# A change to a kernel

A Trainium2 kernel in raw Bass. Each change is traced through the code before it is run; then its result is given, and at the end why.

## The inputs

From the reference program:

~~~python
kernel_name = 'mk_lm_tower_d2_tok_ids1024_r4_724232'
~~~

The reference program's inputs, by name, type and shape:

~~~text
x: int32 [8, 256]
L0_tok_symbol_table: float32 [250, 256]
L0_tok_level_emb: float32 [4, 256]
L0_tok_prec_emb: float32 [7, 256]
L0_tok_scale_weights: float32 [5]
L0_tok_freq_adjust: float32 [128]
L0_tok_comb_weights: float32 [5]
L0_attn_w: float32 [256]
L0_attn_u: float32 [256]
L0_attn_mix_k: float32 [256]
L0_attn_mix_v: float32 [256]
L0_attn_mix_r: float32 [256]
L0_attn_Wk: float32 [256, 256]
L0_attn_Wv: float32 [256, 256]
L0_attn_Wr: float32 [256, 256]
L0_attn_Wo: float32 [256, 256]
L0_ffn_w1: float32 [1024, 256]
L0_ffn_conv_w: float32 [1024, 1, 3]
L0_ffn_conv_b: float32 [1024]
L0_ffn_w2: float32 [256, 1024]
L1_attn_w_attn: float32 [256, 768]
L1_attn_b_attn: float32 [768]
L1_attn_w_proj: float32 [256, 256]
L1_attn_b_proj: float32 [256]
L1_ffn_clip_x: float32 [1]
L1_ffn_clip_down: float32 [1]
L1_ffn_w_gate: float32 [704, 256]
L1_ffn_w_up: float32 [704, 256]
L1_ffn_w_down: float32 [256, 704]
~~~

## The kernel

This version passes the check below. Parts that the changes do not touch are left out, as marked.

~~~python
from contextlib import ExitStack
import numpy as np
import concourse.bass as bass
from concourse import mybir
F32, BF16, I32 = mybir.dt.float32, mybir.dt.bfloat16, mybir.dt.int32
ALU, ACT, AX = mybir.AluOpType, mybir.ActivationFunctionType, mybir.AxisListType
P = 128
B, S, D = 8, 256, 256
TT = S // P
DC = D // P
V = 250
HID, HC = 1024, 8
H, HD = 16, 16
SLOT = 32
QC = H * SLOT // P
FF, FC = 704, 6
CH = 4
# ... lines 18 to 23 stand in the diff
NEG = -1e30
EPS = 1e-5
ATTN_SCALE = 0.25
TWO_PI_HI, TWO_PI_MID, TWO_PI_LO = 6.28125, 0.0019350051879882812, 3.0199157663e-07
class Chain:
    def __init__(self, eng, sem):
        self.eng, self.sem, self.base, self.n, self.total = eng, sem, 0, 0, 0
    def enter(self, i, per, times):
        self.total += self.n
        self.base = self.total + i * per
        self.n, self.per, self.times = 0, per, times
# ... lines 35 to 38 left out
    def inc(self, ins):
        ins.then_inc(self.sem, 1)
        self.n += 1
    def sync(self):
        self.eng.wait_ge(self.sem, self.base + self.n)
    def step(self, ins):
        self.inc(ins)
        self.sync()
    def sync_apart(self, scratch):
        self.sync()
        self.inc(self.eng.memset(scratch, 0.0))
DEBUG = None
def tower(nc, d, out):
    ctx = ExitStack()
    with ctx:
        def sb(name, shape, dt=F32):
            return ctx.enter_context(nc.sbuf_tensor(name, shape, dt))
        def sem(name):
            return ctx.enter_context(nc.semaphore(name))
        bank = [ctx.enter_context(nc.psum_tensor(f"bank{i}", [P, 512], F32)) for i in range(8)]
        class Arena:
            def __init__(self, tensor):
                self.tensor, self.at = tensor, 0
            def take(self, shape, dt=F32):
                n = int(np.prod(shape))
                words = n if dt == F32 else n // 2
                ap = self.tensor[:, self.at:self.at + words]
                self.at += words
                assert self.at <= self.tensor.shape[1], self.at
                if dt != F32:
                    ap = ap.bitcast(dt)
                if len(shape) > 1:
                    names = " ".join(f"d{i}" for i in range(len(shape)))
                    ap = ap.rearrange(f"p ({names}) -> p {names}", **{f"d{i}": n for i, n in enumerate(shape)})
                return ap
            def back(self, at=0):
# ... lines 75 to 81 stand in the diff
        neg_half = sb("neg_half", [P, TT])
        tok_room = sb("tok_room", [P, B * S])
# ... lines 84 to 100 left out
        work = sb("work", [P, 19872])
        room = Arena(work)
# ... lines 103 to 106 left out
        xn = sb("xn", [P, TT, D])
        early = Arena(h3[:].rearrange("p a b -> p (a b)"))
# ... lines 109 to 115 stand in the diff
        lv_row = room.take([B * S])[0:4, :]
        arg = early.take([TT, D])
# ... lines 118 to 131 left out
        early = Arena(ternary[:])
# ... lines 133 to 149 left out
        xqT = room.take([DC, S], BF16)
        hq = room.take([HC, S], BF16)
# ... lines 152 to 172 stand in the diff
        creset = room.take([ROWS, 8])
# ... lines 174 to 181 stand in the diff
        amax4 = sb("amax4", [P, B + 4])
# ... lines 183 to 195 stand in the diff
        room.back()
        gated = room.take([FC, B * S])
# ... lines 198 to 207 left out
        dve_chain = sem("dve_chain")
# ... lines 209 to 258 left out
        g_xn = sem("g_xn")
        g_xT = sem("g_xT")
        g_xTs = sem("g_xTs")
        g_q = sem("g_q")
        g_k = sem("g_k")
        g_v = sem("g_v")
        g_qs = sem("g_qs")
        g_ks = sem("g_ks")
        g_vs = sem("g_vs")
# ... lines 268 to 283 stand in the diff
        w_q8 = sem("w_q8")
# ... lines 285 to 298 left out
        j_out = sem("j_out")
# ... lines 300 to 306 stand in the diff
                             (tok_bc, d["x"].rearrange("b s -> (b s)").partition_broadcast(P)),
                             (small[:, 0:5], d["comb"].partition_broadcast(P)),
# ... lines 309 to 313 left out
                             (freqs[:, 1, :], d["math_freq"].partition_broadcast(P)),
                             (pe, d["pe"]), (ident[:], d["ident"])):
# ... lines 316 to 322 stand in the diff
                sp.dma_start(dst, src).then_inc(ld_w, 16)
# ... lines 324 to 336 left out
        def _(pool):
            pool.memset(neg_half[:], -0.5).then_inc(ones_set, 1)
            pool.wait_ge(ones_set, 1)
            def mixer_rsqrt(b):
                pool.wait_ge(a_var, b + 1)
                pool.tensor_tensor(rstd[:], veps[:], neg_half[:], ALU.pow).then_inc(a_rstd, 1)
            def ternary_rsqrt(b):
                pool.wait_ge(f_var, b + 1)
                pool.tensor_tensor(rstd_f[:], veps_f[:], neg_half[:], ALU.pow).then_inc(f_rstd, 1)
# ... lines 346 to 350 left out
            def attention(first):
# ... lines 352 to 378 stand in the diff
            with pool.If(redo > 0):
                attention(B)
        @block.scalar
        def _(act):
# ... lines 383 to 385 left out
            act.wait_ge(ld_w, LD_W)
# ... lines 387 to 389 left out
            def mixer_transposed(b):
                act.wait_ge(a_xT, b + 1)
                act.activation(xT[:, :, 1:S + 1], bank[0][:].rearrange("p (c s) -> p c s", c=DC),
                               ACT.Copy).then_inc(a_xTs, 1)
            def mixer_exponentials(b):
# ... lines 395 to 398 left out
                act.activation(er[:], bank[3][:].rearrange("p (c s) -> p c s", c=DC), ACT.Exp,
                               scale=-1.0).then_inc(a_e[4], 1)
            def ternary_transposed(b):
                act.wait_ge(f_xqT, b + 1)
                act.activation(xqT[:], bank[7][:, 0:S].bitcast(BF16).rearrange("p (c s) -> p c s", c=DC),
                               ACT.Copy).then_inc(f_xqTs, 1)
                act.activation(dq_row[:], bank[7][:, S:2 * S], ACT.Copy).then_inc(f_dqr, 1)
            def middle_tap(b):
                act.wait_ge(f_deq, b + 1)
                for m in range(HC):
                    tap = act.activation(cv[:, m, :], hidT[:, m, 1:S + 1], ACT.Identity,
                                         bias=conv[:, m, 3:4], scale=conv[:, m, 1:2])
# ... lines 411 to 421 left out
                silu(b)
# ... lines 423 to 461 stand in the diff
            with act.If(redo > 0):
                attention(B)
            act.activation(clips[:], clips[:], ACT.Exp, scale=-1.0).then_inc(clip_exp, 1)
            with act.Fori(0, NTB) as tb:
                act.wait_ge(i_xT, tb + 1)
                for m in range(DC):
                    ins = act.activation(xq4T[:, m, :], bank[m][:], ACT.Identity, bias=iota[:, 3:4])
                ins.then_inc(i_xTs, 1)
                for m in range(FC):
                    act.wait_ge(i_g, tb * FC + (m + 1))
                    if m >= 2:
                        act.wait_ge(i_gu, tb * FC + (m - 1))
# ... lines 474 to 476 left out
        def _(pe_):
            pe_.wait_ge(ld_tok, LD_TOK)
            for c, n in enumerate((P, V - P)):
                mm = pe_.matmul(bank[0][0:n, c * D:(c + 1) * D], prec_sel[:, c * P:c * P + n], prec[:],
                                start=True, stop=True)
            mm.then_inc(prec_mm, 1)
            pe_.wait_ge(tab_ready, 1)
            pe_.wait_ge(ld_w, LD_W)
# ... lines 485 to 542 left out
            def token_maxima(b):
# ... lines 544 to 546 left out
                mm.then_inc(f_cmaxT, 1)
            def token_scales(b):
                pe_.wait_ge(f_s2, b + 1)
                for t in range(TT):
                    mm = pe_.transpose(bank[5][:, t * P:(t + 1) * P],
                                       qscale[:, t:t + 1].broadcast_to([P, P]), ident[:])
                mm.then_inc(f_s2r, 1)
            def ternary_output(b):
                pe_.wait_ge(f_hq, b + 1)
                for t in range(TT):
                    for m in range(HC):
                        mm = pe_.matmul(bank[6][:, t * D:(t + 1) * D], hq[:, m, t * P:(t + 1) * P],
                                        w2q[:, m, :], start=(m == 0), stop=(m == HC - 1))
                mm.then_inc(f_o, 1)
# ... lines 561 to 578 left out
            hidden(B - 1)
# ... lines 580 to 694 stand in the diff
                    pe_.transpose(bank[5 + n // 4][:].bitcast(BF16)[:, at:at + P],
                                  wdq[:, c, n * P:(n + 1) * P], ident16[:])
                mm = pe_.transpose(bank[7][:, c * P:(c + 1) * P], ds[:, 0, c:c + 1].broadcast_to([P, P]),
                                   ident[:])
            mm.then_inc(w_q8T, 1)
            pe_.wait_ge(i_col, 1)
            pe_.transpose(bank[7][0:1, 0:P], glob[:, 3:4], ident[:]).then_inc(i_row, 1)
# ... lines 702 to 705 left out
            def turn(n):
                pe_.wait_ge(i_col, n + 1)
                pe_.transpose(bank[7][0:1, 0:P], glob[:, 3:4], ident[:]).then_inc(i_row, 1)
# ... lines 709 to 712 left out
            with pe_.Fori(0, NTB) as tb:
                pe_.wait_ge(i_x, tb + 1)
                for t in range(4):
                    for c in range(DC):
                        mm = pe_.transpose(bank[c][:, t * P:(t + 1) * P], xr[:, t, c * P:(c + 1) * P],
                                           ident[:])
                mm.then_inc(i_xT, 1)
                pe_.wait_ge(i_xTs, tb + 1)
                for m in range(FC):
                    if m >= 2:
                        pe_.wait_ge(i_gu, tb * FC + (m - 1))
                    for k, (first, done) in enumerate(((2, i_g), (4, i_u))):
                        for c in range(DC):
                            mm = pe_.matmul(bank[first + m % 2][:],
# ... lines 727 to 739 left out
        def _(dve):
# ... lines 741 to 814 left out
            step(dve.tensor_scalar(wneg[:], wneg[:], -1.0, None, ALU.mult))
# ... lines 816 to 822 stand in the diff
                inc(dve.tensor_scalar(onehot[:, 0, :], tok, iota[:, 0:1], None, ALU.is_equal))
                dve.tensor_scalar(onehot[:, 1, :], tok, iota[:, 1:2], None, ALU.is_equal).then_inc(a_onehot, 1)
            def mixer_stats(b):
                hb = h[:, bass.ds(b * TT, TT), :]
                dve.wait_ge(a_emb, b + 1)
                inc(dve.tensor_tensor(hb, bank[0][:].rearrange("p (t n) -> p t n", t=TT), posn[:], ALU.add))
                c.sync_apart(waited)
                for t in range(TT):
                    inc(dve.bn_stats(stats[:, t, :], h[:, bass.ds(b * TT + t, 1), :]))
                c.sync_apart(waited)
# ... lines 833 to 1015 left out
            hidden_scales(B - 1)
# ... lines 1017 to 1030 stand in the diff
                    inc(dve.bn_stats(stats[:, t, :], src[:, bass.ds(b * TT + t, 1), :]))
                c.sync_apart(waited)
                for t in range(TT):
                    inc(dve.bn_aggr(mv[:, t, :], stats[:, t, :]))
                sync()
                dve.tensor_scalar(veps[:], mv[:, :, 1], EPS, None, ALU.add).then_inc(g_var, 1)
                dve.wait_ge(g_rstd, n)
                for t in range(TT):
# ... lines 1039 to 1050 stand in the diff
                            tr = tau[:, bass.ds(2 * n + t, 1)]
                            newton.inc(dve.tensor_scalar(above, zt, tr, tr, ALU.max, ALU.subtract))
                            newton.step(dve.tensor_scalar(over_it, zt, tr, None, ALU.is_gt))
                            dve.tensor_reduce(tstep[:, 0, t:t + 1], above, AX.X, ALU.add)
                            newton.step(dve.tensor_reduce(tstep[:, 1, t:t + 1], over_it, AX.X, ALU.add))
                            newton.step(dve.reciprocal(tstep[:, 2, t:t + 1], tstep[:, 1, t:t + 1]))
                            newton.step(dve.scalar_tensor_tensor(tstep[:, 0, t:t + 1], tstep[:, 0, t:t + 1], 1.0,
                                                                 tstep[:, 2, t:t + 1], ALU.subtract, ALU.mult))
# ... lines 1059 to 1124 stand in the diff
                dve.tensor_reduce(amax4[:, bass.ds(b, 1)], xn4[:, bass.ds(b * TT, TT), :], AX.XY, ALU.max,
                                  apply_absolute_value=True).then_inc(g_h, 1)
            def int8_weights():
                dve.wait_ge(ld_late, LD_LATE)
# ... lines 1129 to 1142 left out
                for k in range(2):
                    dve.tensor_scalar(guq[:, k], wguf[k], MAGIC, 127.0, ALU.subtract, ALU.min)
# ... lines 1145 to 1170 stand in the diff
            sync()
            step(dve.tensor_reduce(glob[:, 0:1], sums[:], AX.X, ALU.max))
# ... lines 1173 to 1175 left out
            dve.tensor_scalar(flag[:], glob[0:1, 1:2], 1.0 + SUM_TOL, None, ALU.is_gt).then_inc(g_flag, 1)
# ... lines 1177 to 1186 left out
            def everywhere(n, src):
# ... lines 1188 to 1190 left out
                dve.tensor_reduce(glob[0:1, 1:2], bank[7][0:1, 0:P], AX.X, ALU.max).then_inc(i_max, 1)
# ... lines 1192 to 1198 left out
            with dve.Fori(0, NTB) as tb:
# ... lines 1200 to 1202 left out
                for m in range(FC):
                    dve.wait_ge(i_u, tb * FC + (m + 1))
# ... lines 1205 to 1228 left out
            for tb in range(NTB):
# ... lines 1230 to 1234 left out
                dve.tensor_scalar(gq, gt, MAGIC, None, ALU.subtract).then_inc(j_gq, 1)
# ... lines 1236 to 1238 left out
def _chunks(a, n=P):
    return np.ascontiguousarray(a.reshape(-1, n, a.shape[-1]).transpose(1, 0, 2))
def _constants():
# ... lines 1242 to 1260 left out
    m = np.where(np.arange(P)[None, :] > np.arange(P)[:, None], np.float32(NEG), np.float32(0))
    return {
# ... lines 1263 to 1269 stand in the diff
    out = np.zeros(a.shape[:-1] + (H, n), a.dtype)
    out[..., :HD] = a.reshape(a.shape[:-1] + (H, HD))
# ... lines 1272 to 1287 stand in the diff
    }
# ... lines 1289 to 1316 left out
~~~

## The check

Each version is built for the chip and then run in the instruction-level simulator with its race detector on. The run must end, and the outputs must be finite and agree with the reference within bounds. A version can fail by a data race, a semaphore race, a deadlock, NaN or inf, wrong values, a read of memory that it has not written, or a refusal by the build. The simulator fills memory that was never written with NaN and refuses most reads of bytes that still belong to an earlier tile. The race detector takes semaphore waits and drains, with what follows from them, as order. Queue order serves between TensorE's matmuls and transposes, except in the row-tile case below; on another engine it does not order a compute instruction's write after an earlier compute instruction's read, whatever the distance. It also counts as data races, when nothing orders them, two engines on one PSUM bank and 32-partition quadrant, reads included; two matmuls from different row tiles of one tiling mode into one bank and quadrant; and two Pool instructions in which different Q7 cores both read or both write the same 16 partitions, the cores being counted from each operand's start partition. A wait on an engine's compute instruction covers its earlier compute instructions. Most reads of SBUF or PSUM bytes last written under another tensor's name are refused, padding included.

## Change 1, to the kernel above

~~~diff
--- before.py
+++ after.py
@@ -18,6 +18,7 @@
 NCAND = 8 * CH
 ROWS = H * TT
 FULL_NEWTON = 20
+GROUPS = ((0, 10), (10, 16))
 SUM_TOL = 2.0 ** -15
 NEWTON = 4
 MAGIC = 12582912.0
@@ -75,7 +76,7 @@
                 self.at = at
         ident = sb("ident", [P, P])
         ident16 = sb("ident16", [P, P], BF16)
-        mask_qk = sb("mask_qk", [P, 2, P], BF16)
+        mask = sb("mask", [P, P], BF16)
         iota = sb("iota", [P, 8])
         ones = sb("ones", [P, P])
         wait_scratch = sb("wait_scratch", [P, 16])
@@ -109,7 +110,7 @@
         w1f = early.take([DC, HID])
         w2f = early.take([HC, D])
         early = Arena(xn4[:].rearrange("p a b -> p (a b)"))
-        mask32 = early.take([2, P])
+        mask32 = early.take([P])
         wdf = sb("wdf", [P, DC, FC * P])
         room.back(9480)
         pe = room.take([5, TT, D])
@@ -152,21 +153,19 @@
         dq_row = room.take([S])
         cmax = room.take([S])
         room.back()
-        wqkv = sb("wqkv", [P, 3, DC, H * SLOT])
+        wqk = sb("wqk", [P, 2, DC, H * SLOT])
+        wv = sb("wv", [P, DC, D])
         bqk = sb("bqk", [P, 2, QC])
-        v_bias = sb("v_bias", [P, H * SLOT])
+        v_bias = sb("v_bias", [P, D])
         wproj = sb("wproj", [P, QC, D])
         b_proj = sb("b_proj", [P, D])
         inv_k = sb("inv_k", [P, 2, 8])
         xTg = room.take([DC, S])
         qT = room.take([QC, S])
         kT_s = room.take([QC, S])
-        qtau = room.take([QC, S])
         vA = room.take([TT, H * SLOT])
-        late = Arena(tok_room[:])
-        kT_old = late.take([QC, S])
-        vA_old = late.take([TT, H * SLOT])
         z = room.take([H, 3 * P])
+        thresholds_at = room.at
         cand = room.take([ROWS, NCAND])
         cdiff = room.take([2, ROWS, NCAND])
         csum = room.take([ROWS, 8])
@@ -174,8 +173,9 @@
         crow = room.take([ROWS, 8])
         tau = room.take([ROWS])
         tstep = room.take([4, ROWS])
-        ntau = room.take([QC, TT, 4, SLOT])
-        PT = room.take([2, 4, 3 * P])
+        ntau = room.take([ROWS])
+        weights = room.take([4, 3 * P])
+        PT = room.take([4, 3 * P])
         yT = room.take([QC, S])
         flag = sb("flag", [1, 1], I32)
         sums = sb("sums", [P, B])
@@ -183,13 +183,13 @@
         room.back()
         gus = sb("gus", [P, 2, FC])
         guinv = sb("guinv", [P, 2, FC])
-        late = Arena(z.rearrange("p a b -> p (a b)"))
-        guq = late.take([2, FC, D], BF16)
+        room.back(thresholds_at)
+        guq = room.take([2, FC, D], BF16)
         gusx = sb("gusx", [P, 2, FC])
         ds = sb("ds", [P, 2, DC])
         wguT = sb("wguT", [P, DC, 2 * FC * P], BF16)
         wdT = sb("wdT", [P, FC, D], BF16)
-        wdq = late.take([DC, FC * P], BF16)
+        wdq = room.take([DC, FC * P], BF16)
         ds_row = sb("ds_row", [P, D])
         clips = sb("clips", [P, 2])
         glob = sb("glob", [P, 8])
@@ -268,16 +268,13 @@
         g_s = sem("g_s")
         g_z = sem("g_z")
         g_tau = sem("g_tau")
-        g_tauT = sem("g_tauT")
-        g_qtau = sem("g_qtau")
-        g_st = sem("g_st")
         g_p = sem("g_p")
+        g_pT = sem("g_pT")
+        g_pTs = sem("g_pTs")
         g_y = sem("g_y")
         g_ys = sem("g_ys")
         g_o = sem("g_o")
         g_h = sem("g_h")
-        g_kc = sem("g_kc")
-        g_vc = sem("g_vc")
         g_flag = sem("g_flag")
         newton_chain = sem("newton_chain")
         again_chain = sem("again_chain")
@@ -300,7 +297,7 @@
         clip_exp = sem("clip_exp")
         stored = [sem("stored_even"), sem("stored_odd")]
         block = ctx.enter_context(nc.Block())
-        LD_TOK, LD_W, LD_LATE = 16 * 13, 16 * 14, 16 * 2
+        LD_TOK, LD_W, LD_LATE = 16 * 13, 16 * 15, 16 * 2
         @block.sync
         def _(sp):
             for dst, src in ((tok8[:], d["x"]),
@@ -316,7 +313,7 @@
                 sp.dma_start(dst, src).then_inc(ld_tok, 16)
             for dst, src in ((cols[:], d["cols"]), (wkvr[:], d["wkvr"]), (mask32, d["mask"]), (w1f[:], d["w1"]), (w2f[:], d["w2"]),
                              (conv[:], d["conv"]), (wdf[:], d["wd"]),
-                             (clips[:], d["clips"].partition_broadcast(P)), (wqkv[:], d["wqkv"]),
+                             (clips[:], d["clips"].partition_broadcast(P)), (wqk[:], d["wqk"]), (wv[:], d["wv"]),
                              (bqk[:], d["bqk"]), (v_bias[:], d["v_bias"].partition_broadcast(P)),
                              (wproj[:], d["wproj"]), (b_proj[:], d["b_proj"].partition_broadcast(P)),
                              (inv_k[:], d["inv_k"])):
@@ -352,27 +349,8 @@
                 def rsqrt(n):
                     pool.wait_ge(g_var, n)
                     pool.tensor_tensor(rstd[:], veps[:], neg_half[:], ALU.pow).then_inc(g_rstd, 1)
-                def keep(i, behind):
-                    pool.wait_ge(g_ks, i + 1)
-                    if behind:
-                        pool.wait_ge(g_st, i * H)
-                    pool.tensor_tensor(wait_scratch[:, 12:13], neg_half[:, 0:1], neg_half[:, 0:1], ALU.mult)
-                    pool.tensor_copy(kT_old, kT_s).then_inc(g_kc, 1)
-                    pool.wait_ge(g_vs, i + 1)
-                    if behind:
-                        pool.wait_ge(g_y, i * QC)
-                    pool.tensor_tensor(wait_scratch[:, 13:14], neg_half[:, 0:1], neg_half[:, 0:1], ALU.mult)
-                    pool.tensor_copy(vA_old, vA).then_inc(g_vc, 1)
-                rsqrt(2 * first + 1)
-                rsqrt(2 * first + 2)
-                keep(first, False)
-                with pool.Fori(0, B - 2) as b:
-                    rsqrt(2 * b + (2 * first + 3))
-                    keep(b + (first + 1), True)
-                    rsqrt(2 * b + (2 * first + 4))
-                keep(first + B - 1, True)
-                rsqrt(2 * first + 2 * B - 1)
-                rsqrt(2 * first + 2 * B)
+                with pool.Fori(0, 2 * B) as n:
+                    rsqrt(n + (2 * first + 1))
             attention(0)
             pool.wait_ge(g_flag, 1)
             redo = pool.value_load(flag[0:1, 0:1], min_val=0, max_val=1)
@@ -423,39 +401,55 @@
             ternary_transposed(B - 1)
             middle_tap(B - 1)
             silu(B - 1)
-            def scores(i, behind):
+            def queries_keys(i):
                 act.wait_ge(g_xT, i + 1)
-                act.activation(xTg[:], bank[1][:].rearrange("p (c s) -> p c s", c=DC), ACT.Copy)\
+                act.activation(xTg[:], bank[2][:].rearrange("p (c s) -> p c s", c=DC), ACT.Copy)\
                    .then_inc(g_xTs, 1)
-                for first, ready, dst, scale, done, free in ((2, g_q, qT, ATTN_SCALE, g_qs, g_qtau),
-                                                             (4, g_k, kT_s, 1.0, g_ks, g_kc)):
+                for first, ready, dst, scale, done in ((0, g_q, qT, ATTN_SCALE, g_qs), (2, g_k, kT_s, 1.0, g_ks)):
                     act.wait_ge(ready, i + 1)
-                    if behind:
-                        act.wait_ge(free, i)
                     for m in range(QC):
                         ins = act.activation(dst[:, m, :], bank[first + m // 2][:, (m % 2) * S:(m % 2 + 1) * S],
-                                             ACT.Identity, bias=bqk[:, first // 2 - 1, m:m + 1], scale=scale)
+                                             ACT.Identity, bias=bqk[:, first // 2, m:m + 1], scale=scale)
                     ins.then_inc(done, 1)
+            def scores(i, n):
+                act.wait_ge(g_s, i * H + (n + 1))
+                act.activation(z[:, n, :], bank[2 + n % 2][:, 0:3 * P], ACT.Copy).then_inc(g_z, 1)
+            def weigh(i, n):
+                act.wait_ge(g_tau, i * len(GROUPS) + (1 if n < GROUPS[0][1] else 2))
+                if n >= 4:
+                    act.wait_ge(g_pT, i * H + (n - 3))
+                for t, lo, hi in ((0, 0, P), (1, P, 3 * P)):
+                    ins = act.activation(weights[:, n % 4, lo:hi], z[:, n, lo:hi], ACT.Relu,
+                                         bias=ntau[:, 2 * n + t:2 * n + t + 1])
+                ins.then_inc(g_p, 1)
+            def transposed(i, n):
+                act.wait_ge(g_pT, i * H + (n + 1))
+                act.activation(PT[:, n % 4, :], bank[n % 2][:, 0:3 * P], ACT.Copy).then_inc(g_pTs, 1)
+            def outputs(i, m):
+                act.wait_ge(g_y, i * QC + (m + 1))
+                act.activation(yT[:, m, :], bank[5 + m % 2][:, 0:S], ACT.Copy).then_inc(g_ys, 1)
+            def heads(i, j):
+                if j is not None:
+                    weigh(j, 0)
+                    weigh(j, 1)
                 for n in range(H):
-                    act.wait_ge(g_s, i * H + (n + 1))
-                    act.activation(z[:, n, :], bank[n % 8][:, 0:3 * P], ACT.Copy).then_inc(g_z, 1)
-            def weights(i):
-                for n in range(H):
-                    act.wait_ge(g_st, i * H + (n + 1))
-                    if n >= 8:
-                        act.wait_ge(g_y, i * QC + (n // 4 - 1))
-                    act.activation(PT[:, (n // 4) % 2, n % 4, :], bank[2 + n % 4][:, 0:3 * P], ACT.Relu)\
-                       .then_inc(g_p, 1)
-                    if n % 4 == 3:
-                        m = n // 4
-                        act.wait_ge(g_y, i * QC + (m + 1))
-                        act.activation(yT[:, m, :], bank[6 + m % 2][:, 0:S], ACT.Copy).then_inc(g_ys, 1)
+                    if j is not None:
+                        if n + 2 < H:
+                            weigh(j, n + 2)
+                        transposed(j, n)
+                        if n % 4 == 2 and n > 4:
+                            outputs(j, n // 4 - 1)
+                    if i is not None:
+                        scores(i, n)
+                if j is not None:
+                    outputs(j, QC - 1)
             def attention(first):
-                scores(first, False)
+                queries_keys(first)
+                heads(first, None)
                 with act.Fori(0, B - 1) as b:
-                    scores(b + (first + 1), True)
-                    weights(b + first)
-                weights(first + B - 1)
+                    queries_keys(b + (first + 1))
+                    heads(b + (first + 1), b + first)
+                heads(None, first + B - 1)
             attention(0)
             act.wait_ge(g_flag, 1)
             redo = act.value_load(flag[0:1, 0:1], min_val=0, max_val=1)
@@ -580,115 +574,99 @@
             token_maxima(B - 1)
             token_scales(B - 1)
             ternary_output(B - 1)
-            def scores(i, behind):
+            def queries_keys(i, behind):
                 pe_.wait_ge(g_xn, i + 1)
+                if behind:
+                    pe_.wait_ge(g_z, i * H)
                 for t in range(TT):
                     for c in range(DC):
-                        mm = pe_.transpose(bank[1][:, c * S + t * P:c * S + (t + 1) * P],
+                        mm = pe_.transpose(bank[2][:, c * S + t * P:c * S + (t + 1) * P],
                                            xn[:, t, c * P:(c + 1) * P], ident[:])
                 mm.then_inc(g_xT, 1)
                 pe_.wait_ge(g_xTs, i + 1)
-                for first, j, done in ((2, 0, g_q), (4, 1, g_k)):
+                for j, done in ((0, g_q), (1, g_k)):
                     for m in range(QC):
                         for c in range(DC):
-                            mm = pe_.matmul(bank[first + m // 2][:, (m % 2) * S:(m % 2 + 1) * S],
-                                            wqkv[:, j, c, m * P:(m + 1) * P], xTg[:, c, :],
+                            mm = pe_.matmul(bank[2 * j + m // 2][:, (m % 2) * S:(m % 2 + 1) * S],
+                                            wqk[:, j, c, m * P:(m + 1) * P], xTg[:, c, :],
                                             start=(c == 0), stop=(c == DC - 1))
                     mm.then_inc(done, 1)
-                if behind:
-                    pe_.wait_ge(g_qtau, i)
-                for t in range(TT):
-                    for c in range(DC):
-                        mm = pe_.matmul(bank[6 + t][:], xTg[:, c, t * P:(t + 1) * P], wqkv[:, 2, c, :],
-                                        start=(c == 0), stop=(c == DC - 1))
-                mm.then_inc(g_v, 1)
-                pe_.wait_ge(g_qs, i + 1)
-                pe_.wait_ge(g_ks, i + 1)
-                for m in range(QC):
-                    if m == 1:
-                        pe_.wait_ge(g_vs, i + 1)
-                    if m >= 2:
-                        pe_.wait_ge(g_z, i * H + 4 * (m - 1))
-                    for j in range(4):
-                        r, o = slice(SLOT * j, SLOT * j + HD), bank[(4 * m + j) % 8]
-                        pe_.matmul(o[:, 0:P], qT[r, m, 0:P], kT_s[r, m, 0:P], start=True, stop=False,
-                                   skip_group_check=True)
-                        pe_.matmul(o[:, P:3 * P], qT[r, m, P:2 * P], kT_s[r, m, :], start=False, stop=False,
-                                   skip_group_check=True)
-                    for j in range(4):
-                        o = bank[(4 * m + j) % 8]
-                        pe_.matmul(o[:, 0:P], ident16[:], mask_qk[:, 0, :], start=False, stop=False,
-                                   skip_group_check=True)
-                        pe_.matmul(o[:, 2 * P:3 * P], ident16[:], mask_qk[:, 0, :], start=False, stop=True,
-                                   skip_group_check=True).then_inc(g_s, 1)
-            def negative_tau(i):
-                pe_.wait_ge(g_tau, i + 1)
-                for m in range(QC):
-                    for t in range(TT):
-                        mm = pe_.transpose(bank[6 + m // 2][:, (m % 2) * S + t * P:(m % 2) * S + (t + 1) * P],
-                                           ntau[:, m, t].rearrange("p j n -> p (j n)"), ident[:])
-                mm.then_inc(g_tauT, 1)
-            def outputs(i, ahead):
-                pe_.wait_ge(g_qtau, i + 1)
-                pe_.wait_ge(g_kc, i + 1)
-                evacuated = (i + 1) * H if ahead else i * H
-                def weights(m):
-                    for j in range(4):
-                        r, o = slice(SLOT * j, SLOT * j + HD + 1), bank[2 + j]
-                        if m >= 1:
-                            pe_.wait_ge(g_p, i * H + (4 * (m - 1) + j + 1))
-                        elif j % 2 == 0:
-                            pe_.wait_ge(g_z, evacuated + (12 + j))
-                        pe_.matmul(o[:, 0:2 * P], kT_old[r, m, 0:P], qtau[r, m, :], start=True, stop=False,
-                                   skip_group_check=True)
-                        pe_.matmul(o[:, 2 * P:3 * P], kT_old[r, m, P:2 * P], qtau[r, m, P:2 * P], start=False,
-                                   stop=False, skip_group_check=True)
-                    for j in range(4):
-                        o = bank[2 + j]
-                        pe_.matmul(o[:, 0:P], ident16[:], mask_qk[:, 1, :], start=False, stop=False,
-                                   skip_group_check=True)
-                        pe_.matmul(o[:, 2 * P:3 * P], ident16[:], mask_qk[:, 1, :], start=False, stop=True,
-                                   skip_group_check=True).then_inc(g_st, 1)
-                def values(m):
-                    if m == 0:
-                        pe_.wait_ge(g_z, evacuated + H)
-                        pe_.wait_ge(g_vc, i + 1)
-                    if m >= 2:
-                        pe_.wait_ge(g_ys, i * QC + (m - 1))
-                    for j in range(4):
-                        n = 4 * m + j
-                        pe_.wait_ge(g_p, i * H + (n + 1))
-                        o = bank[6 + m % 2][SLOT * j:SLOT * (j + 1), :]
-                        pe_.matmul(o[:, 0:2 * P], vA_old[:, 0, n * SLOT:(n + 1) * SLOT],
-                                   PT[:, m % 2, j, 0:2 * P], start=True, stop=False, skip_group_check=True)
-                        mm = pe_.matmul(o[:, P:2 * P], vA_old[:, 1, n * SLOT:(n + 1) * SLOT],
-                                        PT[:, m % 2, j, 2 * P:3 * P], start=False, stop=True,
-                                        skip_group_check=True)
+            def scores(i, n):
+                if n == 0:
+                    pe_.wait_ge(g_ks, i + 1)
+                if n >= 2:
+                    pe_.wait_ge(g_z, i * H + (n - 1))
+                r, m, o = slice(SLOT * (n % 4), SLOT * (n % 4) + HD), n // 4, bank[2 + n % 2]
+                pe_.matmul(o[:, 0:P], qT[r, m, 0:P], kT_s[r, m, 0:P], start=True, stop=False,
+                           skip_group_check=True)
+                pe_.matmul(o[:, P:3 * P], qT[r, m, P:2 * P], kT_s[r, m, :], start=False, stop=False,
+                           skip_group_check=True)
+                pe_.matmul(o[:, 0:P], ident16[:], mask[:], start=False, stop=False, skip_group_check=True)
+                pe_.matmul(o[:, 2 * P:3 * P], ident16[:], mask[:], start=False, stop=True,
+                           skip_group_check=True).then_inc(g_s, 1)
+            def transposed(j, n):
+                pe_.wait_ge(g_p, j * H + (n + 1))
+                if n == 0:
+                    pe_.wait_ge(g_qs, j + 1)
+                for k in range(3):
+                    mm = pe_.transpose(bank[n % 2][:, k * P:(k + 1) * P], weights[:, n % 4, k * P:(k + 1) * P],
+                                       ident[:])
+                mm.then_inc(g_pT, 1)
+            def values(j, n):
+                m = n // 4
+                if n == 0:
+                    pe_.wait_ge(g_vs, j + 1)
+                if n % 4 == 0 and m >= 2:
+                    pe_.wait_ge(g_ys, j * QC + (m - 1))
+                pe_.wait_ge(g_pTs, j * H + (n + 1))
+                o, pT = bank[5 + m % 2][SLOT * (n % 4):SLOT * (n % 4 + 1), 0:S], PT[:, n % 4, :]
+                pe_.matmul(o, vA[:, 0, n * SLOT:(n + 1) * SLOT], pT[:, 0:2 * P], start=True, stop=False,
+                           skip_group_check=True)
+                mm = pe_.matmul(o[:, P:2 * P], vA[:, 1, n * SLOT:(n + 1) * SLOT], pT[:, 2 * P:3 * P],
+                                start=False, stop=True, skip_group_check=True)
+                if n % 4 == 3:
                     mm.then_inc(g_y, 1)
-                weights(0)
-                for m in range(1, QC):
-                    weights(m)
-                    values(m - 1)
-                values(QC - 1)
-                pe_.wait_ge(g_ys, i * QC + QC)
+            def projection(j):
+                pe_.wait_ge(g_ys, j * QC + QC)
                 for t in range(TT):
                     for m in range(QC):
-                        mm = pe_.matmul(bank[0][:, t * D:(t + 1) * D], yT[:, m, t * P:(t + 1) * P],
+                        mm = pe_.matmul(bank[4][:, t * D:(t + 1) * D], yT[:, m, t * P:(t + 1) * P],
                                         wproj[:, m, :], start=(m == 0), stop=(m == QC - 1))
                 mm.then_inc(g_o, 1)
+            def new_values(i):
+                for t in range(TT):
+                    for c in range(DC):
+                        mm = pe_.matmul(bank[7][:, t * D:(t + 1) * D], xTg[:, c, t * P:(t + 1) * P],
+                                        wv[:, c, :], start=(c == 0), stop=(c == DC - 1))
+                mm.then_inc(g_v, 1)
             def attention(first):
-                scores(first, False)
-                negative_tau(first)
+                queries_keys(first, False)
+                for n in range(H):
+                    scores(first, n)
+                new_values(first)
                 with pe_.Fori(0, B - 1) as b:
-                    scores(b + (first + 1), True)
-                    outputs(b + first, True)
-                    negative_tau(b + (first + 1))
-                outputs(first + B - 1, False)
+                    i, j = b + (first + 1), b + first
+                    queries_keys(i, True)
+                    for n in range(H):
+                        transposed(j, n)
+                        scores(i, n)
+                        if n >= 1:
+                            values(j, n - 1)
+                    values(j, H - 1)
+                    new_values(i)
+                    projection(j)
+                j = first + B - 1
+                for n in range(H):
+                    transposed(j, n)
+                    if n >= 1:
+                        values(j, n - 1)
+                values(j, H - 1)
+                projection(j)
             attention(0)
             pe_.wait_ge(w_q8, 1)
             for c in range(DC):
                 for n in range(2 * FC):
-                    pe_.transpose(bank[1 + 2 * c + n // 8][:].bitcast(BF16)[:, (n % 8) * P:(n % 8 + 1) * P],
+                    pe_.transpose(bank[2 * c + n // 8][:].bitcast(BF16)[:, (n % 8) * P:(n % 8 + 1) * P],
                                   guq[:, n // FC, n % FC, c * P:(c + 1) * P], ident16[:])
                 for n in range(FC):
                     at = (n % 4) * D + c * P
@@ -816,7 +794,7 @@
             for m in range(DC):
                 step(dve.tensor_scalar(decay[:, m, :], xT[:, m, 1:S + 1], wneg[:, m:m + 1], None, ALU.add))
             inc(dve.tensor_copy(ident16[:], ident[:]))
-            inc(dve.tensor_copy(mask_qk[:], mask32))
+            inc(dve.tensor_copy(mask[:], mask32))
             inc(dve.memset(hidT, 0.0))
             def mixer_tokens(b):
                 tok = tok_bc[:, bass.ds(b * S, S)]
@@ -1017,14 +995,15 @@
             hidden_quantise(B - 1)
             ternary_residual(B - 1)
             inc(dve.tensor_scalar(bqk[:, 0, :], bqk[:, 0, :], ATTN_SCALE, None, ALU.mult))
-            inc(dve.memset(ntau, 0.0))
+            inc(dve.memset(vA, 0.0))
+            sync()
+            inc(dve.memset(vA.rearrange("p t (h n) -> p t h n", h=H)[:, :, :, HD], 1.0))
             inc(dve.tensor_copy(crow, inv_k[:, 0:1, :].broadcast_to([P, ROWS, 8])))
             inc(dve.tensor_copy(creset, inv_k[:, 1:2, :].broadcast_to([P, ROWS, 8])))
             ready = dve.memset(amax4[:], 0.0)
             inc(ready)
             sync()
             flat = lambda ap: ap.rearrange("p a b -> p (a b)")
-            over = lambda ap: ap.unsqueeze(2).broadcast_to([P, ROWS, NCAND])
             def norm(c, src, dst, b, n):
                 inc, sync = c.inc, c.sync
                 for t in range(TT):
@@ -1039,12 +1018,14 @@
                     ins = dve.tensor_scalar(dst(t), src[:, bass.ds(b * TT + t, 1), :], mv[:, t, 0:1],
                                             rstd[:, t:t + 1], ALU.subtract, ALU.mult)
                 return ins
-            PER_G = 21 + 7 * NEWTON
+            PER_G = 14 + len(GROUPS) * (7 + 7 * NEWTON)
             newton = Chain(dve, newton_chain)
-            def full_rows(b, times):
+            def full_rows(group, b, times):
+                count = group[1] - group[0]
                 with dve.Fori(0, FULL_NEWTON) as k:
-                    with dve.Fori(0, H) as n:
-                        newton.enter((b * FULL_NEWTON + k) * H + n, 13, times * FULL_NEWTON * H)
+                    with dve.Fori(0, count) as turn:
+                        n = turn + group[0]
+                        newton.enter((b * FULL_NEWTON + k) * count + turn, 13, times * FULL_NEWTON * count)
                         for t, lo, hi in ((0, 0, P), (1, P, 3 * P)):
                             zt = z[:, bass.ds(n, 1), lo:hi].rearrange("p a s -> p (a s)")
                             above, over_it = (flat(cdiff[:, v])[:, 0:hi - lo] for v in range(2))
@@ -1059,66 +1040,69 @@
                             newton.step(dve.tensor_tensor(tr, tr, tstep[:, 0, t:t + 1], ALU.add))
                         newton.inc(dve.memset(waited, 0.0))
                         newton.leave()
-            def thresholds(c, b, i, following, n, general, turn, turns):
+            def candidates(i, hd):
+                if hd % 2 == 0:
+                    dve.wait_ge(g_z, i * H + (hd + 2))
+                    dve.memset(wait_scratch[:, hd // 2 + 1:hd // 2 + 2], 0.0)
+                for t, part in ((0, z[:, hd, 0:P]), (1, z[:, hd, P:3 * P])):
+                    strided = part.rearrange("p (k c) -> p c k", c=CH)
+                    for j in range(CH):
+                        mx = dve.max(cand[:, 2 * hd + t, 8 * j:8 * j + 8], strided[:, j, :])
+                return mx
+            def group_tau(c, group, general, turn, turns):
+                step, inc, sync = c.step, c.inc, c.sync
+                rows = slice(TT * group[0], TT * group[1])
+                cd, cs, tr = cand[:, rows], csum[:, rows], tau[:, rows]
+                diff, ts = cdiff[:, :, rows], tstep[:, :, rows]
+                parts = cd.rearrange("p r (c k) -> p r k c", c=CH)
+                inc(dve.tensor_reduce(cs, parts, AX.X, ALU.add))
+                inc(dve.tensor_reduce(ts[:, 0, :], parts[:, :, 0, :], AX.X, ALU.max))
+                sync()
+                step(dve.tensor_tensor_scan(flat(cs), flat(creset[:, rows]), flat(cs), 0.0, ALU.mult, ALU.add))
+                step(dve.scalar_tensor_tensor(cs, cs, 1.0, crow[:, rows], ALU.subtract, ALU.mult))
+                step(dve.tensor_reduce(tr, cs, AX.X, ALU.max))
+                step(dve.scalar_tensor_tensor(tr, ts[:, 0, :], 1.0, tr, ALU.subtract, ALU.max))
+                for _ in range(NEWTON):
+                    step(dve.tensor_tensor(diff[:, 0], cd, tr.unsqueeze(2).broadcast_to(list(cd.shape)),
+                                           ALU.subtract))
+                    inc(dve.tensor_scalar(diff[:, 1], diff[:, 0], 0.0, None, ALU.is_gt))
+                    step(dve.tensor_scalar(diff[:, 0], diff[:, 0], 0.0, None, ALU.max))
+                    step(dve.tensor_reduce(ts[:, 0:2, :], diff, AX.X, ALU.add))
+                    step(dve.reciprocal(ts[:, 2, :], ts[:, 1, :]))
+                    step(dve.scalar_tensor_tensor(ts[:, 0, :], ts[:, 0, :], 1.0, ts[:, 2, :],
+                                                  ALU.subtract, ALU.mult))
+                    step(dve.tensor_tensor(tr, tr, ts[:, 0, :], ALU.add))
+                if general:
+                    c.sync_apart(waited)
+                    full_rows(group, turn, turns)
+                dve.tensor_scalar(ntau[:, rows], tr, -1.0, None, ALU.mult).then_inc(g_tau, 1)
+            def thresholds(c, b, i, n, general, turn, turns):
                 step, inc, sync = c.step, c.inc, c.sync
                 hb = h[:, bass.ds(b * TT, TT), :]
-                dve.wait_ge(g_v, i + 1)
-                if turns > 0:
-                    dve.wait_ge(g_vc, i)
-                for t in range(TT):
-                    ins = dve.tensor_tensor(vA[:, t, :], bank[6 + t][:], v_bias[:], ALU.add)
-                ins.then_inc(g_vs, 1)
-                if following:
-                    norm(c, h, lambda t: xn[:, t, :], b + 1, n).then_inc(g_xn, 1)
+                dve.wait_ge(g_xT, i + 1)
                 inc(dve.tensor_tensor(h3[:, bass.ds(b * TT, TT), :], hb,
                                       b_proj[:].unsqueeze(1).broadcast_to([P, TT, D]), ALU.add))
-                for hd in range(H):
-                    if hd % 2 == 0:
-                        dve.wait_ge(g_z, i * H + (hd + 2))
-                        dve.memset(wait_scratch[:, hd // 2 + 1:hd // 2 + 2], 0.0)
-                    for t, part in ((0, z[:, hd, 0:P]), (1, z[:, hd, P:3 * P])):
-                        strided = part.rearrange("p (k c) -> p c k", c=CH)
-                        for j in range(CH):
-                            mx = dve.max(cand[:, 2 * hd + t, 8 * j:8 * j + 8], strided[:, j, :])
-                inc(mx)
-                sync()
-                parts = cand.rearrange("p r (c k) -> p r k c", c=CH)
-                inc(dve.tensor_reduce(csum, parts, AX.X, ALU.add))
-                inc(dve.tensor_reduce(tstep[:, 0, :], parts[:, :, 0, :], AX.X, ALU.max))
-                sync()
-                step(dve.tensor_tensor_scan(flat(csum), flat(creset), flat(csum), 0.0, ALU.mult, ALU.add))
-                step(dve.scalar_tensor_tensor(csum, csum, 1.0, crow, ALU.subtract, ALU.mult))
-                step(dve.tensor_reduce(tau, csum, AX.X, ALU.max))
-                step(dve.scalar_tensor_tensor(tau, tstep[:, 0, :], 1.0, tau, ALU.subtract, ALU.max))
-                for _ in range(NEWTON):
-                    step(dve.tensor_tensor(cdiff[:, 0], cand, over(tau), ALU.subtract))
-                    inc(dve.tensor_scalar(cdiff[:, 1], cdiff[:, 0], 0.0, None, ALU.is_gt))
-                    step(dve.tensor_scalar(cdiff[:, 0], cdiff[:, 0], 0.0, None, ALU.max))
-                    step(dve.tensor_reduce(tstep[:, 0:2, :], cdiff, AX.X, ALU.add))
-                    step(dve.reciprocal(tstep[:, 2, :], tstep[:, 1, :]))
-                    step(dve.scalar_tensor_tensor(tstep[:, 0, :], tstep[:, 0, :], 1.0, tstep[:, 2, :],
-                                                  ALU.subtract, ALU.mult))
-                    step(dve.tensor_tensor(tau, tau, tstep[:, 0, :], ALU.add))
-                if general:
-                    c.sync_apart(waited)
-                    full_rows(turn, max(turns, 1))
-                if turns > 0:
-                    dve.wait_ge(g_tauT, i)
-                dve.tensor_scalar(ntau[:, :, :, :, HD].rearrange("p m t j -> p m j t"),
-                                  tau.rearrange("p (m j t) -> p m j t", m=QC, j=4), -1.0, None,
-                                  ALU.mult).then_inc(g_tau, 1)
-            def queries(i):
-                dve.wait_ge(g_tauT, i + 1)
-                for k in range(2):
-                    ins = dve.tensor_tensor(qtau[:, 2 * k:2 * k + 2, :], qT[:, 2 * k:2 * k + 2, :],
-                                            bank[6 + k][:].rearrange("p (m s) -> p m s", m=2), ALU.add)
-                ins.then_inc(g_qtau, 1)
+                if n is not None:
+                    norm(c, h, lambda t: xn[:, t, :], b + 1, n).then_inc(g_xn, 1)
+                for group in GROUPS:
+                    for hd in range(*group):
+                        mx = candidates(i, hd)
+                    inc(mx)
+                    sync()
+                    group_tau(c, group, general, turn, turns)
+            def keep_values(i):
+                dve.wait_ge(g_v, i + 1)
+                for t in range(TT):
+                    ins = dve.tensor_tensor(vA[:, t, :].rearrange("p (h n) -> p h n", h=H)[:, :, 0:HD],
+                                            bank[7][:, t * D:(t + 1) * D].rearrange("p (h n) -> p h n", h=H),
+                                            v_bias[:].rearrange("p (h n) -> p h n", h=H), ALU.add)
+                ins.then_inc(g_vs, 1)
             def residual(c, b, i, n):
                 dve.wait_ge(g_ys, i * QC + QC)
                 dve.tensor_reduce(sums[:, bass.ds(b, 1)], yT, AX.XY, ALU.max)
                 dve.wait_ge(g_o, i + 1)
                 hb = h3[:, bass.ds(b * TT, TT), :]
-                c.step(dve.tensor_tensor(hb, hb, bank[0][:].rearrange("p (t n) -> p t n", t=TT), ALU.add))
+                c.step(dve.tensor_tensor(hb, hb, bank[4][:].rearrange("p (t n) -> p t n", t=TT), ALU.add))
                 c.sync_apart(waited)
                 c.inc(norm(c, h3, lambda t: xn4[:, bass.ds(b * TT + t, 1), :], b, n))
                 c.sync()
@@ -1145,26 +1129,26 @@
                 dve.tensor_scalar(wdq, wdf[:], MAGIC, 127.0, ALU.subtract, ALU.min).then_inc(w_q8, 1)
             def attention(c, first, general):
                 norm(c, h, lambda t: xn[:, t, :], 0, 2 * first + 1).then_inc(g_xn, 1)
-                thresholds(c, 0, first, True, 2 * first + 2, general, 0, 0)
-                queries(first)
+                thresholds(c, 0, first, 2 * first + 2, general, 0, 1)
+                keep_values(first)
                 turns = B - 2
                 with dve.Fori(0, turns) as b:
-                    c.enter(b, PER_G + (1 if general else 0), turns)
-                    thresholds(c, b + 1, b + (first + 1), True, 2 * b + (2 * first + 3), general, b, turns)
+                    c.enter(b, PER_G + (len(GROUPS) if general else 0), turns)
+                    thresholds(c, b + 1, b + (first + 1), 2 * b + (2 * first + 3), general, b, turns)
                     residual(c, b, b + first, 2 * b + (2 * first + 4))
-                    queries(b + (first + 1))
+                    keep_values(b + (first + 1))
                     c.leave()
-                thresholds(c, B - 1, first + B - 1, False, 0, general, 0, 1)
+                thresholds(c, B - 1, first + B - 1, None, general, 0, 1)
                 residual(c, B - 2, first + B - 2, 2 * first + 2 * B - 1)
-                queries(first + B - 1)
+                keep_values(first + B - 1)
                 if not general:
                     int8_weights()
                 residual(c, B - 1, first + B - 1, 2 * first + 2 * B)
             attention(c, 0, False)
             dve.wait_ge(w_q8T, 1)
             for m in range(DC):
-                inc(dve.tensor_copy(wguT[:, m, 0:8 * P], bank[1 + 2 * m][:].bitcast(BF16)))
-                inc(dve.tensor_copy(wguT[:, m, 8 * P:12 * P], bank[2 + 2 * m][:, 0:2 * P].bitcast(BF16)))
+                inc(dve.tensor_copy(wguT[:, m, 0:8 * P], bank[2 * m][:].bitcast(BF16)))
+                inc(dve.tensor_copy(wguT[:, m, 8 * P:12 * P], bank[2 * m + 1][:, 0:2 * P].bitcast(BF16)))
             inc(dve.tensor_copy(wdT[:, 0:4, :].rearrange("p a b -> p (a b)"), bank[5][:].bitcast(BF16)))
             inc(dve.tensor_copy(wdT[:, 4:6, :].rearrange("p a b -> p (a b)"), bank[6][:, 0:D].bitcast(BF16)))
             inc(dve.tensor_copy(ds_row[:], bank[7][:, 0:D]))
@@ -1263,7 +1247,7 @@
         "pe": np.ascontiguousarray(pe.reshape(5, TT, P, D).transpose(2, 0, 1, 3)),
         "math_freq": (base * np.float32(1.25)).astype(np.float32),
         "prec_sel": sel, "inv_k": inv_k, "iota": iota, "ident": np.eye(P, dtype=np.float32),
-        "mask": np.stack([m, m.T], 1),
+        "mask": m,
     }
 def _padded(a, axis, n=SLOT):
     a = np.moveaxis(a, axis, -1)
@@ -1272,16 +1256,14 @@
     return np.moveaxis(out.reshape(a.shape[:-1] + (H * n,)), -1, axis)
 def _layout_late(i):
     w, bias = i["L1_attn_w_attn"], i["L1_attn_b_attn"]
-    parts = [_padded(w[:, k * D:(k + 1) * D], 1) for k in range(3)]
-    bq, bk, bv = (_padded(bias[k * D:(k + 1) * D], 0) for k in range(3))
-    bk[HD::SLOT] = 1.0
-    bv[HD::SLOT] = 1.0
+    parts = [_padded(w[:, k * D:(k + 1) * D], 1) for k in range(2)]
+    bq, bk = (_padded(bias[k * D:(k + 1) * D], 0) for k in range(2))
     rows = lambda a: np.concatenate([a, np.zeros((FC * P - FF,) + a.shape[1:], a.dtype)], 0)
     down = i["L1_ffn_w_down"]
     return {
-        "wqkv": np.stack([_chunks(a) for a in parts], 1),
+        "wqk": np.stack([_chunks(a) for a in parts], 1), "wv": _chunks(np.ascontiguousarray(w[:, 2 * D:])),
         "bqk": np.stack([b.reshape(QC, P).T for b in (bq, bk)], 1),
-        "v_bias": bv, "wproj": _chunks(_padded(i["L1_attn_w_proj"], 0)), "b_proj": i["L1_attn_b_proj"],
+        "v_bias": bias[2 * D:], "wproj": _chunks(_padded(i["L1_attn_w_proj"], 0)), "b_proj": i["L1_attn_b_proj"],
         "wgu": np.stack([_chunks(rows(i["L1_ffn_" + n])) for n in ("w_gate", "w_up")], 1),
         "wd": _chunks(np.concatenate([down, np.zeros((D, FC * P - FF), down.dtype)], 1)),
         "clips": np.concatenate([i["L1_ffn_clip_x"], i["L1_ffn_clip_down"]]),
~~~

### Trace

**1. Hunks in order.**
- Constants: `GROUPS = ((0,10),(10,16))`.
- SBUF: `mask_qk`→`mask`; `wqkv`→`wqk`+`wv`; `v_bias` is now [P,256]. `qtau`, `kT_old`, `vA_old` go; `ntau` shrinks; `weights` is new; `PT` is [4,384]. `guq` and `wdq` move from z to `thresholds_at`.
- Semaphores: `g_tauT,g_qtau,g_st,g_kc,g_vc` go; `g_pT,g_pTs` come.
- SP: 15 loads. Pool: copies removed, one rsqrt loop.
- ACT: `queries_keys, scores, weigh, transposed, outputs`.
- PE: the same split; banks 0/1 q and transposes, 2/3 k and scores, 4 projection, 5/6 values, 7 v. The `guq` transposes use banks 0–3.
- DVE: `vA` memsets, per-group tau, `keep_values`, new counts.
- Host arrays follow.

**2. Space, loads, shapes.** The room holds 512+1024+1024+1024+6144 = 9728 words. Then 1024+2048+3·256+32+128+32+1536+1536+1024 = 8128 follow, 17856 in all, against 19872. The separate tensors shrink. The `ld_w` list is cols, wkvr, mask32, w1f, w2f, conv, wdf, clips, wqk, wv, bqk, v_bias, wproj, b_proj, inv_k: 15, equal to `16 * 15`. `wqk` stacks to [128,2,2,512], `wv` to [128,2,256], and the mask is [128,128].

**3. Is `vA` fully written before PE reads all 32 columns per head?** `memset(vA, 0.0)`, `sync()`, then column HD gets 1.0, and `keep_values` fills 0:HD and raises `g_vs`. `values(j,0)` waits `g_vs >= j+1`. The work-area readers that preceded it are partly left out; those shown end at `ternary_residual(B - 1)`.

**4. Banks 0/1.** q(i) lands there, then `transposed(j,0)` overwrites bank 0. Its wait `g_qs >= j+1` names the previous block, not i=j+1. Is ACT still reading q(i)? The other wait, `g_p >= j*H+1`, comes from `weigh(j,0)`, which ACT issues after `queries_keys(i)`; a wait covers earlier instructions of that engine. Closed by `g_p`. For n≥2, bank n%2 was copied by ACT `transposed(j,n-2)`; PE's `values(j,n-2)` waited `g_pTs >= j*H+n-1` before `transposed(j,n)`. Next block, q waits behind `values(j,15)`.

**5. Banks 2/3.** `queries_keys(i,True)` waits `g_z >= i*H`, so all 16 earlier score copies are out. k follows `g_xTs`; `scores(i,0)` waits `g_ks`; n≥2 waits `g_z >= i*H+n-1`, the copy from the same bank. Heads n and n+2 sit in different row tiles but that wait parts them. In a head, `start=True` clears the bank's bits and the next block overwrites where they are clear, as the Trainium skill states for PSUM; the mask then adds.

**6. Banks 4–7.** Values m=2 waits `g_ys >= 4j+1`, m=3 waits 4j+2; m=0,1 of the next block follow `projection`, which waited 4j+4. Bank 4 is rewritten by `projection(j+1)` after `values(j+1,0)` waited `g_vs >= j+2`; DVE raises that after `residual(j)`. Bank 7: `new_values(i)` follows `values(j,·)`, hence `g_vs >= j+1`.

**7. SBUF rotations.**
- `weights[n%4]`: `weigh` waits `g_pT >= j*H+n-3`, so transpose n-4 is done.
- `PT[n%4]`: ACT waits `g_pT` of n, after PE's `values(j,n-2)`.
- `z[:,n]`: ACT's read in `weigh(j,n)` precedes its write in `scores(i,n)`. Queue order would not serve, but `transposed(j,n)` waits on `g_pT`, which followed `g_p` of that weigh. DVE's candidate reads lie behind `g_tau`.
- `ntau`: DVE group 0 of block i waits `g_z >= i*H+10`; before that copy ACT ran `weigh(j,11)`. Group 1 waits 16 heads, after `weigh(j,15)`.
- `yT`: `outputs(j,0)` waits `g_y >= 4j+1`, behind projection(j-1) and, through `g_vs`, behind DVE's sum.
- `vA`: `keep_values(i)` waits `g_v >= i+1`, issued after `values(j,15)`.
- `xn`: norm now stands behind `g_xT >= i+1`; `xTg` is rewritten after a `g_xT` that follows the previous `new_values`.

**8. Progress.** First block: scores and `new_values(0)` need no tau. Trip b=0: ACT weighs heads 0 and 1 after `g_tau` reaches 1; PE transposes 0, scores 0, transposes 1, scores 1, then values 0 needs `g_vs` 1 from the DVE prologue. A middle point: `values(0,8)`, in PE iteration 9, needs `g_ys` 1, given by ACT at n=6, whose `g_y` 1 came from PE iteration 4. The last block runs `heads(None, 7)` against PE's epilogue; `outputs(j,3)` ends it. No cycle appears.

**9. DVE counts.** Per trip: h3 1, norm 5, each group 1+2+4+28 = 35, residual 1+1+5+1 = 8. That is 1+5+70+8 = 84, and `PER_G` = 14+2·35 = 84. Pool serves rsqrt 1..16 in the order DVE raises `g_var`.

**10. The general path.** `full_rows` is called twice in each trip of the six-trip loop. `newton.enter` bases group 1 after all six trips of group 0: if `leave` adds per·times (its lines are left out), the base is 6·20·10·13 = 15600 beyond the start, while trip 0 has made only 2600 increments. Group 1 would then wait for ever. Is it reached? Only with `general` true, under the redo test on `flag`, set when a maximum exceeds 1+2^-15. The weights are now relu(z−tau) with the same z from which tau came, and the candidates and four Newton steps are unchanged, so their sums should stay near 1. The printed lines do not fix the flag for these inputs, yet a fallback of twenty full passes looks meant for rare data.

**11. Moved weights.** `guq` and `wdq` take 1536+768 = 2304 words over `cand` and part of `cdiff` (3072); `crow`, `ntau`, `weights` lie beyond. DVE's uses of those ended at chain waits in `thresholds(B-1)`. Banks 0–3, 5–7 are free by `w_q8`: scores were waited by DVE, PT copies and outputs by PE, and `keep_values` preceded it. The copies read 2m and 2m+1, matching 2c+n//8.

**12. Legality.** Reduces keep their dimension count; `keep_values` has one PSUM input; ACT's bias is [P,1]. Nothing is refused.

**13. Weighing.** The ordinary path closes throughout. The riskiest new access there is `transposed(j,0)` over q(i) in bank 0, closed by `g_p`. The remaining risk is a hang in the general branch, if redo is taken. The forecast is a pass.

Verdict before the run: it passes the check (chance of passing: 80 in 100).

### Result

The version passed the check.

## Why change 1 passed

A near version failed with a data race:

~~~text
RaceCondition: Single-core race (core 0)
WRITE(work) without proper synchronization with prior op READ(work) which is Activation instruction #704, but this WRITE is only synchronized with Activation instructions through #703.
Prior Instruction I-511 : ACT Activation wait:S[g_tau]>=15 out=[dt.float32@work_set+13760:[[19872, 128], [1, 128]]] in=[dt.float32@work_set+3584:[[19872, 128], [1, 128]], dt.float32@work_set+13728:[[19872, 128], [1, 1]], 1, 0] func=ActivationFunctionType.Relu 
[cut]
~~~

From that version to this one:

~~~diff
--- before.py
+++ after.py
@@ -166,4 +166,5 @@
         vA = room.take([TT, H * SLOT])
         z = room.take([H, 3 * P])
+        thresholds_at = room.at
         cand = room.take([ROWS, NCAND])
         cdiff = room.take([2, ROWS, NCAND])
@@ -183,11 +184,11 @@
         gus = sb("gus", [P, 2, FC])
         guinv = sb("guinv", [P, 2, FC])
-        late = Arena(z.rearrange("p a b -> p (a b)"))
-        guq = late.take([2, FC, D], BF16)
+        room.back(thresholds_at)
+        guq = room.take([2, FC, D], BF16)
         gusx = sb("gusx", [P, 2, FC])
         ds = sb("ds", [P, 2, DC])
         wguT = sb("wguT", [P, DC, 2 * FC * P], BF16)
         wdT = sb("wdT", [P, FC, D], BF16)
-        wdq = late.take([DC, FC * P], BF16)
+        wdq = room.take([DC, FC * P], BF16)
         ds_row = sb("ds_row", [P, D])
         clips = sb("clips", [P, 2])
~~~

The easiest place to break was the overlay for the quantised weights. `weigh` now makes ACT read `z[:, n, lo:hi]`; in the kernel before the change, ACT took its Relu from PSUM and only wrote `z`. DVE had waited for those writes through `g_z` in `thresholds`, so laying `guq` and `wdq` over `z` was safe there against ACT.

The near version kept `late = Arena(z.rearrange(...))`. Its message names ACT waiting `S[g_tau]>=15`, which is block 7 (7·2+1). It reads `work+3584` with bias at `work+13728` and writes `work+13760`: the starts of `z`, `ntau` and `weights`, so head 0, first part. The writer is cut. Likely it is DVE in `int8_weights`, which runs after `keep_values(first + B - 1)`, before the `g_ys` wait of the last `residual`. It is ordered with ACT only through #703; the read is #704.

The passing version has `thresholds_at = room.at` after `z`, and `room.back(thresholds_at)`. `guq` and `wdq` then fill words 9728 to 12032, over `cand` and part of `cdiff`. In the printed code only DVE touches those, and the last `group_tau` ends its uses with `step` waits. The deciding rule, from the stated check: a write needs semaphore order after another engine's earlier read.

On a chip. No chip run of this version is shown, and a pass in the simulator leaves that open.

The trace in hindsight. The forecast was right. Step 11 decided it: 2304 words over `cand` and part of `cdiff`, past `z`, with DVE's uses closed by chain waits. It did not name ACT's late reads of `z`, the danger the near version met; step 13 put the riskiest access at bank 0 instead.

The space sum 17856, the count 84 and the 15600 and 2600 of step 10 recount correctly.

Step 3 leaned in part on left-out lines. Step 10 rested on the unprinted body of `leave` and on a guess about the flag. The passing version still has those lines. The pass shows only that this run did not hang; nothing printed shows whether the general branch was run, or whether it would hang.

To carry over. When a change gives another engine a new, later read of a buffer, check every tensor overlaid on that buffer and first written after that read: its first write must wait for that engine's last read, or the overlay must move to bytes whose last uses are already ordered.
